# A change to a kernel

A Trainium2 kernel in Tile. Each change is traced through the code before it is run; then its result is given, and at the end why.

## The inputs

From the reference program:

~~~python
kernel_name = 'mk_adaln_d1_jaxref_r4_076eb0'
~~~

The reference program's inputs, by name, type and shape:

~~~text
L0_attn_hidden_states: float32 [2, 1024, 1024]
L0_attn_Wqkv: float32 [3072, 1024]
L0_attn_q_ln_w: float32 [1024]
L0_attn_q_ln_b: float32 [1024]
L0_attn_k_ln_w: float32 [1024]
L0_attn_k_ln_b: float32 [1024]
L0_attn_Wout: float32 [1024, 1024]
L0_ffn_Wg: float32 [2752, 1024]
L0_ffn_Wu: float32 [2752, 1024]
L0_ffn_Wd: float32 [1024, 2752]
L0_ffn_ag: float32 [2752]
L0_ffn_au: float32 [2752]
L0_ffn_ad: float32 [1024]
L0_c: float32 [2, 1024]
L0_wmod: float32 [1024, 6144]
~~~

## The kernel

This version passes the check below. Parts that the changes do not touch are left out, as marked.

~~~python
import itertools
from contextlib import ExitStack
import numpy as np
import concourse.bass as bass
import concourse.tile as tile
from concourse import mybir
from concourse.bass import ds, ts
from concourse.masks import make_identity
from concourse._compat import with_exitstack
FP = mybir.dt.float32
AF = mybir.ActivationFunctionType
ALU = mybir.AluOpType
PSUM = bass.MemoryType.PSUM
DRAM = bass.MemoryType.DRAM
P = 128
H = 32
HD = 32
# ... lines 18 to 50 left out
):
    nc = tc.nc
    B, S, D = x.shape
    INTER = wg_t.shape[1]
    KC = D // P
# ... lines 56 to 58 left out
    HALF = D // 2
    const = ctx.enter_context(tc.tile_pool(name="const", bufs=1))
    dram = ctx.enter_context(tc.tile_pool(name="dram", bufs=1, space=DRAM))
    x1_dram = [
        dram.tile([P, D], FP, tag=f"x1_{t}", name=f"x1_{t}") for t in range(B * NT)
    ]
    ident = const.tile([P, P], FP, name="ident")
    make_identity(nc, ident)
    ones = const.tile([P, P], FP, name="ones")
# ... lines 68 to 81 left out
        r0 = (h % 4) * HD
        nc.gpsimd.memset(qfac[r0 : r0 + HD, h // 4 : h // 4 + 1], -SCALE / SLOPES[h])
    R_QW = B * KC
    R_QB, R_KW, R_KB, R_AD = R_QW + KC, R_QW + 2 * KC, R_QW + 3 * KC, R_QW + 4 * KC
    R_AG = R_AD + KC
    R_AU = R_AG + NIC
    NR = R_AU + NIC
    vt = const.tile([P, NR], FP, name="vt")
    modt = const.tile([P, NMOD, KC, B], FP, name="modt")
    with tc.tile_pool(name="prep", bufs=1) as prep, tc.tile_pool(
        name="wmod", bufs=4
    ) as wmp, tc.tile_pool(name="prep_ps", bufs=6, space=PSUM) as pps, tc.tile_pool(
        name="prep_tp", bufs=1, space=PSUM
    ) as ptp:
        rows = prep.tile([P, P], FP, name="rows")
# ... lines 97 to 121 left out
        mrow = prep.tile([B, NMOD * D], FP, name="mrow")
# ... lines 123 to 145 left out
            sgn = prep.tile([P, KC, B], FP, tag="sgn", name=f"sgn{m}")
            nc.vector.tensor_scalar(sgn, modt[:, m], 0.0, 2.0, ALU.is_ge, ALU.mult)
            nc.vector.tensor_scalar_add(sgn, sgn, -1.0)
            mag = prep.tile([P, KC, B], FP, tag="mag", name=f"mag{m}")
# ... lines 150 to 154 left out
    def spread(dst, m, b, small, psum_tile):
        for k in range(KC):
            dg = small.tile([P, P], FP, tag="dg", name=f"dg_{m}_{b}_{k}")
            nc.vector.tensor_scalar_mul(dg, ident, modt[:, m, k, b : b + 1])
            nc.tensor.matmul(psum_tile[:, ts(k, P)], ones, dg, start=True, stop=True)
        nc.vector.tensor_copy(dst, psum_tile)
# ... lines 161 to 182 left out
    with tc.tile_pool(name="qkv", bufs=1) as qkvp:
        for b in range(B):
# ... lines 185 to 187 left out
            with tc.tile_pool(name="hT", bufs=1) as hp, tc.tile_pool(
                name="wq", bufs=12
            ) as wqp, tc.tile_pool(name="xin", bufs=2) as xp, tc.tile_pool(
                name="raw", bufs=2
            ) as rawp, tc.tile_pool(name="qsmall", bufs=4) as sm, tc.tile_pool(
                name="mm_ps", bufs=2, space=PSUM
            ) as mmp, tc.tile_pool(name="tp_ps", bufs=4, space=PSUM) as tpp:
# ... lines 195 to 207 left out
                def turn(part, t, raw):
                    dst, r_w, r_b = ((qT, R_QW, R_QB), (kT, R_KW, R_KB))[part]
                    transpose_affine(
                        lambda k: dst[:, k, ts(t, P)],
                        raw,
                        lambda k: vt[:, r_w + k : r_w + k + 1],
                        lambda k: vt[:, r_b + k : r_b + k + 1],
                        tpp,
                        f"qk{b}_{part}_{t}",
                    )
# ... lines 218 to 243 left out
            with tc.tile_pool(name="wo", bufs=1) as wop, tc.tile_pool(
                name="att", bufs=3
            ) as ap_, tc.tile_pool(name="tok", bufs=2) as tkp, tc.tile_pool(
                name="asmall", bufs=4
            ) as sm, tc.tile_pool(name="sc_ps", bufs=2, space=PSUM) as scp, tc.tile_pool(
                name="pt_ps", bufs=2, space=PSUM
            ) as ptp, tc.tile_pool(name="av_ps", bufs=2, space=PSUM) as avp:
# ... lines 251 to 258 left out
                        ao = tkp.tile([P, D], FP, tag="ao", name=f"ao_{b}_{qt}")
                        sums = sm.tile([P, H], FP, tag="sums", name=f"sums_{b}_{qt}")
# ... lines 261 to 351 left out
    with tc.tile_pool(name="ffn", bufs=1) as fp, tc.tile_pool(name="fsmall", bufs=3) as sm:
        x2 = [fp.tile([P, D], FP, tag=f"x2_{t}", name=f"x2_{t}") for t in range(B * NT)]
        h2T = [fp.tile([P, KC, 512], FP, tag=f"h2T_{g}", name=f"h2T_{g}") for g in range(B * S // 512)]
        gb = [fp.tile([P, D], FP, tag=f"gb{b}", name=f"gb{b}") for b in range(B)]
        with tc.tile_pool(name="xn", bufs=2) as xp, tc.tile_pool(
            name="tp2_ps", bufs=4, space=PSUM
        ) as tpp, tc.tile_pool(name="gb_ps", bufs=1, space=PSUM) as gbp:
            for b in range(B):
                gps = gbp.tile([P, D], FP, tag="gps", name=f"gbps_{b}")
# ... lines 361 to 374 left out
        with tc.tile_pool(name="wgu", bufs=2) as wp, tc.tile_pool(
            name="wd", bufs=2
        ) as wdp, tc.tile_pool(name="act", bufs=3) as acp, tc.tile_pool(
            name="gu_ps", bufs=2, space=PSUM
        ) as gup, tc.tile_pool(name="dn_ps", bufs=4, space=PSUM) as dnp:
# ... lines 380 to 390 left out
            pending = None
            for i in range(NIC):
# ... lines 393 to 408 left out
                for tb in range(B * S // 512):
# ... lines 410 to 428 left out
                    pending = (i, n, tb, act, wds[tb * 512 // S])
# ... lines 430 to 450 left out
):
    nc = tc.nc
    B, S, D = x.shape
    INTER = wg_t.shape[1]
    KC = D // P
    NT = S // P
    NIC = (INTER + P - 1) // P
    NMOD = wmod.shape[1] // D
    HALF = D // 2
    QB = 512
# ... lines 461 to 463 left out
    const = work.enter_context(tc.tile_pool(name="const", bufs=1))
    dram = ctx.enter_context(tc.tile_pool(name="dram", bufs=1, space=DRAM))
    x1_dram = [
        dram.tile([P, D], FP, tag=f"x1_{t}", name=f"x1_{t}") for t in range(B * NT)
    ]
    hop_dram = [
        [dram.tile([P, 7, KC // 2, P], FP, tag=f"hop_{b}_{j}", name=f"hop_{b}_{j}") for j in range(NT // 2)]
        for b in range(B)
    ]
    qk_dram = [
        [dram.tile([P, KC, S], FP, tag=f"qk_{b}_{r}", name=f"qk_{b}_{r}") for r in range(2)]
        for b in range(B)
    ]
    v_dram = [dram.tile([P, NT, D], FP, tag=f"v_{b}", name=f"v_{b}") for b in range(B)]
    ao_dram = [
        [dram.tile([P, KC, QB], FP, tag=f"ao_{b}_{qb}", name=f"ao_{b}_{qb}") for qb in range(S // QB)]
        for b in range(B)
    ]
    wt_dram = [
        dram.tile([P, 4, KC // 2, HALF], FP, tag=f"wt_{r}", name=f"wt_{r}") for r in range(4)
    ]
    sum_dram, rec_dram = (
        [
            [dram.tile([H, QB], FP, tag=f"{n}_{b}_{qb}", name=f"{n}_{b}_{qb}") for qb in range(S // QB)]
            for b in range(B)
# ... lines 489 to 494 stand in the diff
    NJ = NT // 2
    h2_dram = [
        [dram.tile([P, KC, 2, P], FP, tag=f"h2_{b}_{j}", name=f"h2_{b}_{j}") for j in range(NJ)]
        for b in range(B)
    ]
    bop_dram = {
        o: dram.tile([P, 7, NJ, 2, P], FP, tag=f"bop_{o}", name=f"bop_{o}") for o in OUTER
    }
    wd_dram = {
        o: dram.tile([P, NSB, 2, HALF], FP, tag=f"wdop_{o}", name=f"wdop_{o}")
        for o in ("T1", "T2", "T3", "T4")
    }
    AOUT = ("A11", "A12", "S2", "S1", "S3", "S4", "A22")
    act_dram = {
        q: dram.tile([P, NSB, 2, 2, HALF], FP, tag=f"act_{q}", name=f"act_{q}") for q in AOUT
    }
    rest_dram = [
        dram.tile([P, B, NJ, 2, P], FP, tag=f"actr_{r}", name=f"actr_{r}") for r in range(2)
    ]
    ident = const.tile([P, P], FP, name="ident")
    make_identity(nc, ident)
    ones = const.tile([P, P], FP, name="ones")
# ... lines 517 to 520 left out
    with tc.tile_pool(name="kwp", bufs=1) as kwp:
        for span, e, h0, h1 in ((128, 7, 0, 4), (256, 6, 4, 8), (QB, 4, 8, H)):
# ... lines 523 to 534 left out
    R_QW = B * KC
    R_QB, R_KW, R_KB, R_AD = R_QW + KC, R_QW + 2 * KC, R_QW + 3 * KC, R_QW + 4 * KC
    R_AG = R_AD + KC
    R_AU = R_AG + NIC
    NR = R_AU + NIC
    vt = const.tile([P, NR], FP, name="vt")
    modt = const.tile([P, NMOD, KC, B], FP, name="modt")
    MC = 32
    sc = const.tile([P, KC, MC], FP, name="sc")
    nc.gpsimd.memset(sc, 0.0)
    GC = 4 * 512
    def mod_product(ps, wm, k, n0):
        for n in range(2):
            tc.keep_in_program_order(
                nc.tensor.matmul(
                    ps[ts(n0 + n, MC), :], sc[:, k, :], wm[:, ts(n, 512)],
# ... lines 551 to 557 stand in the diff
            nc.tensor.transpose(psum_tile[:, r, :], mrow[:, ts(r, P)], ident)
        nc.vector.tensor_copy(
            modt[:, 2 * g : 2 * g + 2].rearrange("p m (h r) b -> p (m h) r b", r=4),
            psum_tile.rearrange("p r (n c) -> p n r c", c=MC)[:, :, :, 0:B],
        )
# ... lines 563 to 580 stand in the diff
        tc.keep_in_program_order(eng.dma_start(wm, wmod[ts(k, P), ds(g * GC + n0 * 512, 1024)]))
        return wm
    early = ctx.enter_context(ExitStack())
    qpools = [
        early.enter_context(tc.tile_pool(name=n, bufs=k))
        for n, k in (("a", 2), ("w", 1), ("raw", 4), ("part", 1), ("qs", 1), ("xin", 2), ("qsmall", 2))
    ]
    with tc.tile_pool(name="prep", bufs=1) as prep, tc.tile_pool(
        name="wmod", bufs=2 * KC
    ) as wmp, tc.tile_pool(name="prep_ps", bufs=1, space=PSUM) as pps:
# ... lines 591 to 609 left out
        rows = prep.tile([P, P], FP, name="rows")
        nc.vector.memset(rows, 0.0)
        for r, v in ((R_QW, q_ln_w), (R_QB, q_ln_b), (R_KW, k_ln_w), (R_KB, k_ln_b), (R_AD, ad)):
            nc.scalar.dma_start(rows[r : r + KC, :], v.rearrange("(k p) -> k p", p=P))
        full = INTER // P
        rest = INTER - full * P
        for r, v, at in ((R_AG, ag, 0), (R_AU, au, 64)):
            nc.scalar.dma_start(
                rows[r : r + full, :], v[0 : full * P].rearrange("(k p) -> k p", p=P)
            )
            if rest:
                nc.scalar.dma_start(
                    rows[r + full : r + full + 1, at : at + rest], v[full * P : INTER].rearrange("(o p) -> o p", o=1)
                )
        vps = pps.tile([P, P], FP, name="vps")
# ... lines 625 to 638 stand in the diff
        for m, t in enumerate(tiles):
            st = small.tile([P, 2, 6], FP, tag=f"st{m}", name=f"st_{nm}_{m}")
            for j in range(2):
                nc.vector.bn_stats(st[:, j, :], t[:, ts(j, HALF)])
            nc.vector.bn_aggr(mv[:, m, :], st)
        ve = small.tile([P, n], FP, tag="ve", name=f"ve_{nm}")
        nc.vector.tensor_scalar_add(ve, mv[:, :, 1], EPS)
        lv = small.tile([P, n], FP, tag="lv", name=f"lv_{nm}")
        nc.scalar.activation(lv, mv[:, :, 1], AF.Ln, bias=eps_t)
        rstd = small.tile([P, n], FP, tag="rstd", name=f"rstd_{nm}")
        nc.scalar.activation(rstd, lv, AF.Exp, scale=-0.5)
        fix = small.tile([P, n], FP, tag="fix", name=f"fix_{nm}")
# ... lines 651 to 659 left out
    TURN = 0.6
# ... lines 661 to 663 left out
    def matmul(*args, **kw_):
        return in_order(nc.tensor.matmul(*args, **kw_))
    def transpose(*args, **kw_):
        return in_order(nc.tensor.transpose(*args, **kw_))
    class Banks:
# ... lines 669 to 677 left out
        def turn(self):
            self.seen = self.made
            self.nt = (self.nt + 1) % len(self.others)
            return self.others[self.nt]
    SEVEN = (
        ("x", "A11", "B11", "P1"), ("y", "A12", "B21", "P2"), ("x", "S2", "T2", "U2"),
        ("y", "S1", "T1", "P5"), ("x", "S3", "T3", "U3"), ("y", "S4", "B22", "P53"),
        ("x", "A22", "T4", "U6"),
# ... lines 686 to 688 left out
    SLOT = {q: i for i, q in enumerate(("A11", "A12", "S3", "A22", "S1", "S2", "S4"))}
    def sums_a(a, e0, e1):
        v = {q: a[:, i] for q, i in SLOT.items()}
        e0.tensor_add(v["S1"], v["S3"], v["A22"])
# ... lines 693 to 705 stand in the diff
        if not made:
            nc.gpsimd.tensor_sub(bt["T1"], bt["T3"], bt["B11"])
# ... lines 708 to 716 stand in the diff
        for c_, qa, qb_, q in SEVEN:
            bank = x if c_ == "x" else y
            first = q in ("P1", "P2", "P5")
            for j in range(KC // 2):
                matmul(
                    bank, a(qa, j), bt[qb_][:, j, :],
# ... lines 723 to 729 stand in the diff
            yield from between(q)
    def turned(tile_, t_bank, dst, mul, add, g, shared=True):
        tp = t_bank.rearrange("p (j c) -> p j c", j=4)
        for j in range(4):
            transpose(tp[:, j, :], tile_[:, ts(4 * g + j, P)], ident)
        for j in range(4):
            k = 4 * g + j
            if j % 2 == 0 or not shared:
                nc.vector.tensor_scalar(dst(k), tp[:, j, :], mul(k), add(k), ALU.mult, ALU.add)
            else:
                nc.scalar.activation(dst(k), tp[:, j, :], AF.Identity, scale=mul(k), bias=add(k))
    def column(t, r):
        return lambda k: t[:, r + k : r + k + 1]
    class Todo:
# ... lines 744 to 747 left out
        def run(self, n, all_=False):
            for _ in range(min(n, len(self.list))):
                if not all_ and not self.banks.fresh():
                    return
                self.list.pop(0)(self.banks.turn())
                yield TURN
        def places(self, q0, n):
            order = [q for _, _, _, q in SEVEN]
            def between(q):
                if order.index(q) >= q0:
                    yield from self.run(n)
            return between
    def tokens(b, j, todo, ap_, xp, sm):
# ... lines 761 to 767 left out
        for m in range(2):
            for g in range(2):
                def go(bank, m=m, g=g):
                    q = (("A11", "A12"), ("S3", "A22"))[m][g]
                    turned(
                        xs[m], bank, lambda k: a[:, SLOT[q], k % 4, :],
                        lambda k: modt[:, 1, k, b : b + 1], lambda k: modt[:, 0, k, b : b + 1], g,
                    )
                    if (m, g) == (1, 1):
                        sums_a(a, nc.vector, nc.gpsimd)
                        nc.sync.dma_start(hop_dram[b][j], a)
# ... lines 779 to 781 left out
    def projections(b, pools, banks, places, extra=None):
        ap_, wp_, rawp, partp, qsp, xp, sm = pools
        todo = Todo(banks)
        made = {}
        if b == 0:
            made[0] = tokens(b, 0, todo, ap_, xp, sm)
        for part in range(3):
            bt = weights_b(wp_, wqkv_t[:, ts(part, D)], f"{b}_{part}", wt_dram[part], b > 0)
            for j in range(NT // 2):
# ... lines 791 to 807 left out
                def read(q, bank):
# ... lines 809 to 813 left out
                    dst = raws[m][:, ts(n, HALF)]
# ... lines 815 to 832 left out
                for m in range(2):
                    for g in range(2):
                        def go(bank, m=m, g=g, raws=raws, qs=qs, r_w=r_w, r_b=r_b, part=part, j=j):
                            turned(
                                raws[m], bank, lambda k: qs[:, k, m, :], column(vt, r_w), column(vt, r_b), g, b == 0
                            )
                            if (m, g) == (1, 1):
                                nc.sync.dma_start(
                                    qk_dram[b][part][:, :, ds(2 * j * P, 2 * P)],
                                    qs.rearrange("p k m t -> p k (m t)"),
                                )
# ... lines 844 to 857 left out
    def attention(pools, adders, banks):
# ... lines 859 to 874 left out
        def scores(b, qb, k, jb):
            qc, kc, _ = chunks[b, qb, k]
            y0 = max(qb * QB, jb * P)
# ... lines 878 to 882 left out
            for half in (1, 0):
# ... lines 884 to 888 left out
                for g in range(2):
                    r0 = (2 * half + g) * HD
# ... lines 891 to 915 left out
        def weigh(b, qb, k, jb, ps):
            y0 = max(qb * QB, jb * P)
# ... lines 918 to 929 left out
            if jb == last:
                ao = rsp.tile([P, QB], FP, tag="ao", name=f"aot_{b}_{k}_{qb}")
                nc.scalar.copy(ao, acc[0])
                nc.sync.dma_start(ao_dram[b][qb][:, k, :], ao)
            if jb:
                for half in range(2):
                    dst = acc[1][half][:, :, ds(off, n)]
                    adders[b](half, jb).tensor_add(dst, dst, ps[half][:, :, 0:n])
        def settle(b, qb, k, ps):
            sm = banks.turn()
# ... lines 940 to 962 left out
        for i, u in enumerate(UNITS + [None] * (LAG + 2)):
# ... lines 964 to 969 left out
            if i >= LAG and queue:
                b, qb, k, jb, ps = queue.pop(0)
# ... lines 972 to 991 left out
        for _ in dense:
            pass
    def alone(dense):
        for _ in dense:
            pass
# ... lines 997 to 1008 left out
    def down_weights(i, pool):
# ... lines 1010 to 1014 left out
        B11, B12, B21, B22 = (w[:, 2 * kh : 2 * kh + 2, n] for kh, n in ((0, 0), (0, 1), (1, 0), (1, 1)))
# ... lines 1016 to 1022 left out
    def out_weights(i, pool):
        w = pool.tile([P, 5, HALF], FP, tag="wos", name=f"wos_{i}")
        for kh in range(2):
            nc.sync.dma_start(w[:, 2 * kh : 2 * kh + 2], wout_t[ds((kh * 4 + i) * P, P), :].rearrange("p (n e) -> p n e", n=2))
# ... lines 1027 to 1031 left out
            nc.sync.dma_start(wt_dram[3][:, r, i], w[:, at])
    def down_operand(o, l, c):
        if o in wd_dram:
            return wd_dram[o][:, :, l, ts(c, 256)]
# ... lines 1036 to 1083 stand in the diff
                nc.sync.dma_start(xr, x[b, ts(qts[m], P), :])
                xs.append(xr)
            part_t = {}
            def read(q, bank):
                if q in ("P1", "U2", "P5"):
                    part_t[q] = partp.tile([P, 512], FP, tag=q, name=f"o{q}_{b}_{j}")
                    nc.scalar.copy(part_t[q], bank)
                    return
                m, n = QUAD[q]
                yg = partp.tile([P, 512], FP, tag=f"yg{n}", name=f"yg_{q}_{b}_{j}")
                if q == "U6":
                    nc.vector.tensor_mul(yg, ga[:, ts(n, HALF)], bank)
                else:
# ... lines 1097 to 1103 stand in the diff
            xn = []
            for m in range(2):
                t_ = tkp.tile([P, D], FP, tag="xn", name=f"xn_{b}_{qts[m]}", bufs=2)
                xn.append(t_)
            normalize(xs, xn, sm, f"f{b}_{j}")
            h2 = keep(b, j)
            for m in range(2):
                for g in range(2):
                    def go(bank, m=m, g=g, xn=xn, h2=h2, j=j):
                        turned(
                            xn[m], bank, lambda k: h2[:, k, m, :],
                            lambda k: modt[:, 4, k, b : b + 1], lambda k: modt[:, 3, k, b : b + 1], g, False,
                        )
                        if (m, g) == (1, 1):
                            nc.sync.dma_start(h2_dram[b][j], h2)
                            if b == 0:
# ... lines 1120 to 1131 stand in the diff
        nc.vector.tensor_sub(t1, lo1, t1)
        nc.vector.tensor_sub(t2, hi1, t1)
        nc.gpsimd.tensor_sub(t3, hi1, lo1)
        nc.gpsimd.tensor_sub(t4, t4, t2)
        for o, v, eng in (
            ("T2", t2, nc.vector), ("T1", t1, nc.vector), ("T3", t3, nc.gpsimd),
            ("B22", hi1, nc.vector), ("T4", t4, nc.gpsimd),
# ... lines 1139 to 1145 stand in the diff
        return nc.gpsimd if half and jb % 2 else nc.vector
    def rest_weights(pool):
        w = [pool.tile([P, KC, P], FP, name=f"restw{r}") for r in range(3)]
        (r0, n0), (r1, n1) = REST
        nc.gpsimd.memset(w[2], 0.0)
        for dst, src_, r, n in (
            (w[0], wg_t, r0, n0), (w[1], wu_t, r0, n0),
            (w[2][:, :, 0:n1], wg_t, r1, n1), (w[2][:, :, 64 : 64 + n1], wu_t, r1, n1),
# ... lines 1154 to 1169 stand in the diff
                for k in range(KC):
                    matmul(bank, rest_w[r][:, k, :], hl[:, k, :], start=(k == 0), stop=(k == KC - 1))
                ps.append(bank)
                yield 3.4
            sg = pool.tile([P, 2, 256], FP, tag="rsg", name=f"rsg_{b}_{j}")
            ac = pool.tile([P, 2, 256], FP, tag="rac", name=f"rac_{b}_{j}")
            nc.scalar.activation(sg[:, 0], ps[0], AF.Silu, scale=vt[:, R_AG + ib : R_AG + ib + 1])
            nc.scalar.activation(
                sg[64 : 64 + n1, 1], ps[2][0:n1], AF.Silu, scale=vt[0:n1, R_AG + ib + 1 : R_AG + ib + 2]
            )
            nc.vector.scalar_tensor_tensor(
                ac[:, 0], ps[1], vt[:, R_AU + ib : R_AU + ib + 1], sg[:, 0], ALU.mult, ALU.mult
            )
            nc.vector.scalar_tensor_tensor(
                ac[64 : 64 + n1, 1], ps[2][64 : 64 + n1],
                vt[64 : 64 + n1, R_AU + ib + 1 : R_AU + ib + 2], sg[64 : 64 + n1, 1], ALU.mult, ALU.mult,
            )
            nc.sync.dma_start(rest_dram[0][:, b, j], ac[:, 0].rearrange("p (h t) -> p h t", h=2))
            nc.sync.dma_start(
                rest_dram[1][0:n1, b, j], ac[64 : 64 + n1, 1].rearrange("p (h t) -> p h t", h=2)
            )
    def in_range(pool, psp):
# ... lines 1192 to 1196 left out
        lows = psp.tile([P, 512], FP, tag="rp", name="lows")[0:1, 0:P]
        transpose(lows, low, ident)
# ... lines 1199 to 1204 left out
    bankp = late_pools.enter_context(tc.tile_pool(name="bank", bufs=1, space=PSUM, side="right"))
    three = [bankp.tile([P, 512], FP, tag=f"bank{i}", name=f"bank{i}") for i in range(3)]
    with ExitStack() as st:
        five = st.enter_context(tc.tile_pool(name="five", bufs=1, space=PSUM))
        wmr = st.enter_context(tc.tile_pool(name="wmr", bufs=4))
# ... lines 1210 to 1215 stand in the diff
        pieces = [(g, k, n0) for k in range(KC) for g in sums for n0 in (0, 2)]
        AHEAD = 3
        loaded = [mod_load(wmr, nc.sync, *pieces[i]) for i in range(AHEAD)]
        left = list(range(len(pieces)))
        def late(todo, n):
            for i in left[:n]:
                def go(bank, i=i):
                    g, k, n0 = pieces[i]
                    if i + AHEAD < len(pieces):
                        loaded.append(mod_load(wmr, nc.sync, *pieces[i + AHEAD]))
                    mod_product(sums[g], loaded.pop(0), k, n0)
                todo.add(go)
            del left[:n]
        def extra(todo, n):
            if n in (1, 2, 5, 6):
                out_weights((1, 2, 5, 6).index(n), wosp)
            if n in (5, 7, 8, 9):
# ... lines 1233 to 1243 stand in the diff
            if us == "mark":
                break
        banks.others = banks.others[0:1]
        banks.nt = 0
    att = ctx.enter_context(ExitStack())
    apools = [
        att.enter_context(tc.tile_pool(name=n, bufs=k, side="right"))
        for n, k in (("chunk", 2), ("prob", 6), ("rs", 1))
    ] + [
        att.enter_context(tc.tile_pool(name=n, bufs=k, space=PSUM))
# ... lines 1254 to 1257 left out
    kept = {}
    right = {}
    def keep(b, j):
        pool, tag = (right["rest"], f"kept{j % 2}") if b == 1 and j >= NJ - 2 else (right["hb"], "h2")
        kept[b, j] = pool.tile([P, KC, 2, P], FP, tag=tag, name=f"h2t_{b}_{j}")
        return kept[b, j]
    out_args = []
    def dense_work():
        yield from dense0
        yield from projections(1, qpools, banks, 1)
        early.close()
        hbp = right["hb"] = ost.enter_context(tc.tile_pool(name="hb", bufs=1))
        wop = ost.enter_context(tc.tile_pool(name="wo", bufs=1))
        opools = [
            ost.enter_context(tc.tile_pool(name=n, bufs=k))
# ... lines 1273 to 1281 stand in the diff
    ]
# ... lines 1283 to 1307 stand in the diff
    STAGES = (
        ("A11", "B11", None, "X"), ("A12", "B21", "X", "C"), ("S2", "T2", "X", "X"),
        ("S1", "T1", None, "Z"), ("S3", "T3", "X", "X"), ("S4", "B22", "T", "T"),
        ("A22", "T4", "X", "X"),
    )
    CHAIN = tuple((c_, qa, qb_, q) for c_, qa, qb_, q in SEVEN)
    def merge(q, bank, to, frm, part_t, pool, nm):
        if q in ("P1", "U2", "P5"):
            m, n = {"P1": (0, 0), "U2": (0, 1), "P5": (1, 1)}[q]
            part_t[q] = pool.tile(list(bank.shape), FP, tag=f"{nm[0]}{q}", name=f"{nm}_{q}")
            if frm is None:
                nc.scalar.copy(part_t[q], bank)
# ... lines 1320 to 1329 left out
    with ExitStack() as ff:
        ffp = [ff.enter_context(tc.tile_pool(name="ff_b", bufs=4, space=PSUM, side="right"))]
        turns = [0]
        def ffbank(nm):
            turns[0] += 1
            return ffp[(turns[0] - 1) // 4 % 2].tile([P, 512], FP, tag="ff", name=nm)
        with ExitStack() as gu:
            def open_(name, bufs=1):
                return gu.enter_context(tc.tile_pool(name=name, bufs=bufs))
# ... lines 1339 to 1343 left out
                        W[mat][q] = (wlp if q == "A22" else wap if q[0] == "A" else wbp).tile(
                            [P, 4, 2, P], FP, tag=f"{mat}{q}", name=f"w{mat}{q}_{s}"
                        )
# ... lines 1347 to 1358 left out
                    nc.gpsimd.tensor_add(o["S1"], o["S3"], o["A22"])
                    nc.gpsimd.tensor_sub(o["S2"], o["S1"], o["A11"])
                    nc.gpsimd.tensor_sub(o["S3"], o["A11"], o["S3"])
                    nc.gpsimd.tensor_sub(o["S4"], o["A12"], o["S2"])
            def gate_inner(W, s, n_):
                ins = {}
                for mat in ("g", "u"):
                    v = W[mat][STAGES[n_][0]].rearrange("p (q c) l f -> p q c l f", q=2)
                    a11, a12, a21, a22 = v[:, 0, :, 0], v[:, 1, :, 0], v[:, 0, :, 1], v[:, 1, :, 1]
                    si = wip.tile([P, 4, 2, P], FP, tag=f"si{mat}", name=f"si{mat}_{s}_{n_}")
                    nc.gpsimd.tensor_add(si[:, 0], a21, a22)
                    nc.gpsimd.tensor_sub(si[:, 1], si[:, 0], a11)
                    nc.gpsimd.tensor_sub(si[:, 2], a11, a21)
                    nc.gpsimd.tensor_sub(si[:, 3], a12, si[:, 1])
                    ins[mat] = dict(
                        A11=a11, A12=a12, A22=a22, S1=si[:, 0], S2=si[:, 1], S3=si[:, 2], S4=si[:, 3]
                    )
                return ins
            def moving(s, n_, i):
                qb_ = CHAIN[i][2]
                bt = bsp.tile([P, NJ, 2, P], FP, tag="bt", name=f"bt_{s}_{n_}_{i}")
                nc.sync.dma_start(bt, bop_dram[STAGES[n_][1]][:, INNER.index(qb_)])
                return bt
# ... lines 1382 to 1397 stand in the diff
                gate_sums(W)
                res = {}
                def result(mat, x_):
                    if (mat, x_) not in res:
                        res[mat, x_] = {"X": rxp, "C": rcp}.get(x_, rzp).tile(
                            [P, 2, 2, 512], FP, tag=f"{mat}{x_}", name=f"{mat}{x_}_{s}",
                            bufs=2 if (mat, x_) == ("u", "X") else None,
                        )
                    return res[mat, x_]
                def final(x_, m, q):
                    g, u = res["g", x_], res["u", x_]
# ... lines 1409 to 1414 left out
                    if q != "A21":
                        nc.sync.dma_start(act_dram[q][:, s], u)
                for n_, (oa, ob, frm, to) in enumerate(STAGES):
# ... lines 1418 to 1420 left out
                    bank = {
                        (mat, c_): ffbank(f"{mat}{c_}_{s}_{n_}")
                        for mat in ("g", "u")
                        for c_ in ("x", "y")
                    }
                    part = {"g": {}, "u": {}}
                    tiles = {
                        mat: (None if frm is None else result(mat, frm), result(mat, to)) for mat in ("g", "u")
# ... lines 1429 to 1434 stand in the diff
                                nc.tensor.matmul(
                                    ps.rearrange("p (j t) -> p j t", j=NJ), ins[mat][qa][:, c2, :], bt[:, :, c2, :],
                                    start=(q in ("P1", "P2", "P5") and c2 == 0), stop=(c2 == 1),
                                    skip_group_check=True,
                                )
                            f_, t_ = tiles[mat]
                            merge(
                                q, ps, lambda m, n: t_[:, m, n, :],
                                None if f_ is None else (lambda m, n: f_[:, m, n, :]),
# ... lines 1444 to 1453 left out
                    elif oa == "S3":
                        for mat in ("g", "u"):
                            nc.gpsimd.tensor_add(res[mat, "Z"], res[mat, "X"], res[mat, "Z"])
                        final("Z", 1, "A22")
                    elif oa == "S4":
                        final("T", 0, "A21")
                    elif oa == "A22":
                        final("X", 1, "A12")
                a11, a12, a21, a22 = (res["u", x_] for x_ in ("C", "X", "T", "Z"))
                for l in range(2):
# ... lines 1464 to 1482 stand in the diff
            ra = [dlp.tile([P, B, NJ, 2, P], FP, name=f"ra{r}") for r in range(2)]
            rw = [dlp.tile([P, D], FP, name=f"rw{r}") for r in range(2)]
            for b in range(B):
                gb.append(dlp.tile([P, D], FP, name=f"gb{b}"))
            res = {}
            def finish(x_, b, n, i):
                c_ = res[x_, i]
                for th in range(2):
                    ps = ffbank(f"dr_{x_}_{i}_{th}")
                    for r, (_, rows_) in enumerate(REST):
                        nc.tensor.matmul(
                            ps, ra[r][0:rows_, b, i, th, :], rw[r][0:rows_, ts(n, HALF)],
# ... lines 1495 to 1502 left out
            for n_, (oa, ob, frm, to) in enumerate(STAGES):
# ... lines 1504 to 1509 left out
                nc.vector.tensor_sub(wt["T1"], wt["B12"], wt["B11"])
                nc.vector.tensor_sub(wt["T2"], wt["B22"], wt["T1"])
                nc.gpsimd.tensor_sub(wt["T3"], wt["B22"], wt["B12"])
                nc.gpsimd.tensor_sub(wt["T4"], wt["B21"], wt["T2"])
                for i in range(NJ):
# ... lines 1515 to 1519 left out
                    a11, a12, a21, a22 = v[:, :, 0, 0], v[:, :, 1, 0], v[:, :, 0, 1], v[:, :, 1, 1]
# ... lines 1521 to 1526 left out
                    bank = {
# ... lines 1528 to 1533 left out
                    for c_, qa, qb_, q in CHAIN:
                        for s in range(NSB):
                            nc.tensor.matmul(
                                bank[c_], ins[qa][:, s, :], wt[qb_][:, s, :],
# ... lines 1538 to 1540 left out
                        merge(
                            q, bank[c_], lambda m, n: t_[:, m, ts(n, 256)],
                            None if f_ is None else (lambda m, n: f_[:, m, ts(n, 256)]),
                            part, dpp, f"d_{n_}_{i}",
                        )
                    if oa == "A12":
                        if i == 0:
                            for r, (r0, rows_) in enumerate(REST):
# ... lines 1549 to 1557 stand in the diff
                        nc.gpsimd.tensor_add(res["T", i], res["X", i], res["Z", i])
                    elif oa == "S3":
                        nc.gpsimd.tensor_add(res["Z", i], res["X", i], res["Z", i])
                        finish("Z", 1, 1, i)
                    elif oa == "S4":
                        finish("T", 0, 1, i)
                    elif oa == "A22":
# ... lines 1565 to 1589 left out
def kernel(**inputs):
# ... lines 1591 to 1594 left out
    for name, transposed in _INS:
# ... lines 1596 to 1598 left out
        args.append(
            nc.dram_tensor(
# ... lines 1601 to 1604 left out
    args.append(nc.dram_tensor("out_0_dram", shape, FP, kind="ExternalOutput").ap())
# ... lines 1606 to 1609 left out
~~~

## The check

Each version is built for the chip and then run in the instruction-level simulator with its race detector on. The run must end, and the outputs must be finite and agree with the reference within bounds. A version can fail by a data race, a semaphore race, a deadlock, NaN or inf, wrong values, a read of memory that it has not written, or a refusal by the build. The simulator fills memory that was never written with NaN and refuses most reads of bytes that still belong to an earlier tile. Tile gives a tile its slot at its first write; tiles of one tag take their slots in the order in which the code first writes them, while other ready work may be reordered; a deadlock over slots is found when the kernel is built. The race detector takes semaphore waits and drains, with what follows from them, as order. Queue order serves between TensorE's matmuls and transposes, except in the row-tile case below; on another engine it does not order a compute instruction's write after an earlier compute instruction's read, whatever the distance. It also counts as data races, when nothing orders them, two engines on one PSUM bank and 32-partition quadrant, reads included; two matmuls from different row tiles of one tiling mode into one bank and quadrant; and two Pool instructions in which different Q7 cores both read or both write the same 16 partitions, the cores being counted from each operand's start partition. A wait on an engine's compute instruction covers its earlier compute instructions. Most reads of SBUF or PSUM bytes last written under another tensor's name are refused, padding included.

## Change 1, to the kernel above

~~~diff
--- before.py
+++ after.py
@@ -489,6 +489,7 @@
         ]
         for n in ("sum", "rec")
     )
+    gate_dram = {m: dram.tile([B, D], FP, tag=f"gate_{m}", name=f"gate_{m}") for m in (2, 5)}
     NSB = INTER // (4 * P)
     REST = [(r, min(P, INTER - r)) for r in range(NSB * 4 * P, INTER, P)]
     assert len(REST) == 2 and REST[0][1] == P and REST[1][1] <= 64 and B == 2
@@ -551,7 +552,7 @@
                     start=(k == 0), stop=(k == KC - 1),
                 )
             )
-    def mod_vectors(g, ps, pool, psum_tile):
+    def mod_vectors(g, ps, pool, psum_tile, adrow=None):
         mrow = pool.tile([P, 512], FP, tag="mrow", name=f"mrow_{g}")
         nc.vector.tensor_copy(mrow, ps)
         for r in range(4):
@@ -563,18 +564,20 @@
         for m in (2 * g, 2 * g + 1):
             if m in (1, 4):
                 nc.vector.tensor_scalar_add(modt[:, m], modt[:, m], 1.0)
-            if m in (2, 5):
-                sgn = pool.tile([P, KC, B], FP, tag="sgn", name=f"sgn{m}")
-                nc.vector.tensor_scalar(sgn, modt[:, m], 0.0, 2.0, ALU.is_ge, ALU.mult)
+            if m in gate_dram:
+                r0 = (m - 2 * g) * 2 * MC
+                row = mrow[r0 : r0 + 2 * MC, :]
+                sgn = pool.tile([P, 512], FP, tag="sgn", name=f"sgn{m}")[r0 : r0 + 2 * MC, :]
+                nc.vector.tensor_scalar(sgn, row, 0.0, 2.0, ALU.is_ge, ALU.mult)
                 nc.vector.tensor_scalar_add(sgn, sgn, -1.0)
-                mag = pool.tile([P, KC, B], FP, tag="mag", name=f"mag{m}")
-                nc.vector.tensor_mul(mag, sgn, modt[:, m])
-                nc.vector.tensor_scalar_max(mag, mag, 0.25)
-                nc.vector.tensor_mul(modt[:, m], sgn, mag)
-            if m == 5:
-                for b in range(B):
-                    nc.vector.tensor_mul(
-                        modt[:, 5, :, b], modt[:, 5, :, b], vt[:, R_AD : R_AD + KC]
+                nc.vector.tensor_mul(row, sgn, row)
+                nc.vector.tensor_scalar_max(row, row, 0.25)
+                nc.vector.tensor_mul(row, sgn, row)
+                if m == 5:
+                    nc.vector.tensor_mul(row, row, adrow[r0 : r0 + 2 * MC, :])
+                for n in range(2):
+                    nc.sync.dma_start(
+                        gate_dram[m][:, ts(n, 512)], mrow[r0 + n * MC : r0 + n * MC + B, :]
                     )
     def mod_load(pool, eng, g, k, n0):
         wm = pool.tile([P, 1024], FP, tag="wm", name=f"wm_{g}_{k}_{n0}")
@@ -625,14 +628,6 @@
         nc.tensor.transpose(vps, rows, ident)
         nc.vector.tensor_copy(vt, vps[:, 0:NR])
         nc.vector.tensor_scalar_mul(vt[:, R_QW : R_QB + KC], vt[:, R_QW : R_QB + KC], SCALE)
-    def spread(dst, m, b, small, psum_tile, ks=None):
-        for j, k in enumerate(range(KC) if ks is None else ks):
-            dg = small.tile([P, P], FP, tag="dg", name=f"dg_{m}_{b}_{k}")
-            nc.vector.tensor_scalar_mul(dg, ident, modt[:, m, k, b : b + 1])
-            tc.keep_in_program_order(
-                nc.tensor.matmul(psum_tile[:, ts(j, P)], ones, dg, start=True, stop=True)
-            )
-        nc.vector.tensor_copy(dst, psum_tile)
     def normalize(tiles, outs, small, nm):
         n = len(tiles)
         mv = small.tile([P, n, 2], FP, tag="mv", name=f"mv_{nm}")
@@ -693,13 +688,18 @@
         e0.tensor_sub(v["S2"], v["S1"], v["A11"])
         e1.tensor_sub(v["S3"], v["A11"], v["S3"])
         e1.tensor_sub(v["S4"], v["A12"], v["S2"])
-    def weights_b(pool, w, nm, sums=None, made=False):
+    def weights_b(pool, w, nm, sums, made):
         bt = {
             q: pool.tile([P, KC // 2, HALF], FP, tag=f"w{q}", name=f"w{q}_{nm}")
             for q in ("B11", "B21", "T3", "B22", "T1", "T2", "T4")
         }
-        for q, kh, n in (("B11", 0, 0), ("B21", 1, 0), ("T3", 0, 1), ("B22", 1, 1)):
-            if q != "T3" or not made:
+        blocks = {"B11": (0, 0), "B21": (1, 0), "T3": (0, 1), "B22": (1, 1)}
+        parts = {"T4": 0, "T1": 1, "T2": 2, "T3": 3}
+        for q in ("B11", "B21", "T2", "T1", "T3", "B22", "T4") if made else blocks:
+            if made and q in parts:
+                nc.sync.dma_start(bt[q], sums[:, parts[q]])
+            else:
+                kh, n = blocks[q]
                 nc.sync.dma_start(
                     bt[q], w[ds(kh * D // 2, D // 2), ds(n * HALF, HALF)].rearrange("(k p) f -> p k f", p=P)
                 )
@@ -708,9 +708,9 @@
             nc.vector.tensor_sub(bt["T2"], bt["B22"], bt["T1"])
             nc.gpsimd.tensor_sub(bt["T3"], bt["B22"], bt["T3"])
             nc.gpsimd.tensor_sub(bt["T4"], bt["B21"], bt["T2"])
-        if sums is not None:
-            for r, q in ((2, "T2"), (1, "T1"), (3, "T3"), (0, "T4")):
-                nc.sync.dma_start(*((bt[q], sums[:, r]) if made else (sums[:, r], bt[q])))
+        if not made:
+            for q in ("T2", "T1", "T3", "T4"):
+                nc.sync.dma_start(sums[:, parts[q]], bt[q])
         return bt
     def seven(a, bt, banks, read, between, grain):
         x, y = banks.pair()
@@ -723,7 +723,9 @@
                     start=(first and j == 0), stop=(j == KC // 2 - 1), skip_group_check=True,
                 )
                 if j % grain == grain - 1 and j < KC // 2 - 1:
+                    banks.made += 1
                     yield grain * MM
+                    yield from between(q)
             read(q, bank)
             banks.made += 1
             yield grain * MM
@@ -1036,48 +1038,46 @@
         kh, n = {"B11": (0, 0), "B21": (1, 0), "B22": (1, 1)}[o]
         rows_ = wd_t[0 : NSB * 4 * P, :].rearrange("(s m l p) e -> m l p s e", m=2, l=2, p=P)
         return rows_[kh, l][:, :, ds(n * HALF + c * 256, 256)]
+    def operand(b, j, ap_):
+        qb, y0 = 2 * j * P // QB, 2 * j * P % QB
+        rb = ap_.tile([P, KC, 2 * P], FP, tag="rb", name=f"rb_{b}_{j}")
+        for g in range(4):
+            nc.sync.dma_start(
+                rb[ts(g, HD)],
+                rec_dram[b][qb].rearrange("(k g) q -> g k q", g=4)[g][:, ds(y0, 2 * P)].partition_broadcast(HD),
+            )
+        a = {
+            q: ap_.tile(
+                [P, KC // 2, P], FP, tag=q, name=f"ao{q}_{b}_{j}",
+                bufs=2 if q in ("A21", "A22") else None,
+            )
+            for q in ("A11", "A12", "A21", "A22", "S1", "S2", "S4")
+        }
+        for m, kh, q, eng in (
+            (0, 0, "A11", nc.vector), (0, 1, "A12", nc.gpsimd), (1, 1, "A22", nc.vector), (1, 0, "A21", nc.gpsimd),
+        ):
+            nc.sync.dma_start(a[q], ao_dram[b][qb][:, ds(kh * 4, 4), ds(y0 + m * P, P)])
+            eng.tensor_mul(a[q], a[q], rb[:, ds(kh * 4, 4), ts(m, P)])
+        nc.vector.tensor_add(a["S1"], a["A21"], a["A22"])
+        nc.vector.tensor_sub(a["S2"], a["S1"], a["A11"])
+        a["S3"] = a["A21"]
+        nc.gpsimd.tensor_sub(a["S3"], a["A11"], a["A21"])
+        nc.gpsimd.tensor_sub(a["S4"], a["A12"], a["S2"])
+        return a
     gates = {}
-    def output(b, js, pools, banks, bt, todo, keep):
+    def output(b, js, pools, banks, bt, todo, keep, made={}):
         gap_, ap_, tkp, partp, hbp, sm = pools
         while (b, 2 * js[0] * P // QB) not in settled:
             yield None
         if b not in gates:
             gates[b] = gap_.tile([P, D], FP, tag="ga", name=f"ga_{b}")
-            for n in range(2):
-                spread(gates[b][:, ts(n, HALF)], 2, b, sm, banks.turn(), range(4 * n, 4 * n + 4))
-                yield TURN
+            nc.sync.dma_start(gates[b], gate_dram[2][b].partition_broadcast(P))
         ga = gates[b]
-        def operand(j):
-            qb, y0 = 2 * j * P // QB, 2 * j * P % QB
-            rb = ap_.tile([P, KC, 2 * P], FP, tag="rb", name=f"rb_{b}_{j}")
-            for g in range(4):
-                nc.sync.dma_start(
-                    rb[ts(g, HD)],
-                    rec_dram[b][qb].rearrange("(k g) q -> g k q", g=4)[g][:, ds(y0, 2 * P)].partition_broadcast(HD),
-                )
-            a = {
-                q: ap_.tile(
-                    [P, KC // 2, P], FP, tag=q, name=f"ao{q}_{b}_{j}",
-                    bufs=2 if q in ("A21", "A22") else None,
-                )
-                for q in ("A11", "A12", "A21", "A22", "S1", "S2", "S4")
-            }
-            for m, kh, q, eng in (
-                (1, 1, "A22", nc.vector), (1, 0, "A21", nc.gpsimd), (0, 0, "A11", nc.vector), (0, 1, "A12", nc.gpsimd),
-            ):
-                nc.sync.dma_start(a[q], ao_dram[b][qb][:, ds(kh * 4, 4), ds(y0 + m * P, P)])
-                eng.tensor_mul(a[q], a[q], rb[:, ds(kh * 4, 4), ts(m, P)])
-            nc.vector.tensor_add(a["S1"], a["A21"], a["A22"])
-            nc.vector.tensor_sub(a["S2"], a["S1"], a["A11"])
-            a["S3"] = a["A21"]
-            nc.gpsimd.tensor_sub(a["S3"], a["A11"], a["A21"])
-            nc.gpsimd.tensor_sub(a["S4"], a["A12"], a["S2"])
-            return a
         for j in js:
             while (b, 2 * j * P // QB) not in settled:
                 yield None
             qts = (2 * j, 2 * j + 1)
-            a = operand(j)
+            a = made.get((b, j)) or operand(b, j, ap_)
             xs = []
             for m in range(2):
                 xr = tkp.tile([P, D], FP, tag="xr", name=f"xr_{b}_{qts[m]}")
@@ -1097,7 +1097,7 @@
                     nc.vector.tensor_add(yg, part_t[MATE[q]], bank)
                     nc.gpsimd.tensor_mul(yg, yg, ga[:, ts(n, HALF)])
                 nc.gpsimd.tensor_add(xs[m][:, ts(n, HALF)], xs[m][:, ts(n, HALF)], yg)
-            yield from seven(lambda q, i: a[q][:, i, :], bt, banks, read, todo.places(2, 1), 2)
+            yield from seven(lambda q, i: a[q][:, i, :], bt, banks, read, todo.places(1, 1), 2)
             yield from todo.run(len(todo.list), True)
             for m in range(2):
                 nc.sync.dma_start(x1_dram[b * NT + qts[m]], xs[m])
@@ -1120,12 +1120,7 @@
                                 inner_b("B11", h2[:, 0 : KC // 2], j, hbp, nc.vector)
                                 inner_b("B21", h2[:, KC // 2 :], j, hbp, nc.vector)
                     todo.add(go)
-    def second_batch(j, pool, h1=None):
-        h0 = pool.tile([P, KC, 2, P], FP, tag="hl", name=f"h0_{j}", bufs=2)
-        if h1 is None:
-            h1 = pool.tile([P, KC, 2, P], FP, tag=f"kept{j % 2}", name=f"h1_{j}")
-            nc.sync.dma_start(h1, h2_dram[1][j])
-        nc.sync.dma_start(h0, h2_dram[0][j])
+    def second_batch(j, pool, h0, h1):
         oo = pool.tile([P, 2, KC // 2, 2, P], FP, tag="oo", name=f"oo_{j}")
         t1, t4, lo1, hi1 = h0[:, 0 : KC // 2], h0[:, KC // 2 :], h1[:, 0 : KC // 2], h1[:, KC // 2 :]
         t2, t3 = oo[:, 0], oo[:, 1]
@@ -1139,7 +1134,7 @@
         ):
             inner_b(o, v, j, pool, eng)
     OUT_US = 112.0
-    LEAD, DENSE0, DENSE1 = 16.0, 370.0, 160.0
+    LEAD, DENSE0, DENSE1 = 16.0, 370.0, 136.0
     def halves(half, jb):
         return (nc.vector, nc.gpsimd)[half]
     def mostly(half, jb):
@@ -1154,16 +1149,11 @@
         ):
             nc.sync.dma_start(dst, src_[:, ds(r, n)].rearrange("(k p) f -> p k f", p=P))
         return w
-    def rest_rows(pairs, rest_w, pool, psp, kept={}):
+    def rest_rows(pairs, rest_w, pool, psp, tiles):
         n1 = REST[1][1]
         ib = 4 * NSB
         for b, j in pairs:
-            if (b, j) in kept:
-                hl = kept[b, j].rearrange("p k h t -> p k (h t)")
-            else:
-                hl = pool.tile([P, KC, 2, P], FP, tag="hl", name=f"hl_{b}_{j}", bufs=2)
-                nc.sync.dma_start(hl, h2_dram[b][j])
-                hl = hl.rearrange("p k h t -> p k (h t)")
+            hl = tiles[b, j].rearrange("p k h t -> p k (h t)")
             ps = []
             for r in range(3):
                 bank = psp.tile([P, 512], FP, tag="rp", name=f"rest_{b}_{j}_{r}")[:, 0:256]
@@ -1210,6 +1200,8 @@
         mrw = st.enter_context(tc.tile_pool(name="mrw", bufs=1))
         wosp = st.enter_context(tc.tile_pool(name="wos", bufs=1))
         nxp = st.enter_context(tc.tile_pool(name="next", bufs=1))
+        adrow = mrw.tile([P, 512], FP, name="adrow")
+        nc.gpsimd.memset(adrow, 1.0)
         more = [five.tile([P, 512], FP, tag=f"more{i}", name=f"more{i}") for i in range(5)]
         banks = Banks(three[0:2], three[2:3] + more[2:5])
         sums = {g: more[g - 1] for g in range(1, NMOD // 2)}
@@ -1233,11 +1225,17 @@
                 tokens(1, (5, 7, 8, 9).index(n), todo, nxp, nxp, qpools[-1])
             if 4 <= n < 9:
                 late(todo, 7)
+            if n == 4:
+                for b in range(B):
+                    for q in range(2):
+                        nc.sync.dma_start(adrow[64 + 32 * q + b, :], ad[ts(q, 512)])
             if n == 9:
                 assert not left
                 for g, ps in sums.items():
                     todo.add(
-                        lambda bank, g=g, ps=ps: mod_vectors(g, ps, mrw, bank.rearrange("p (r c) -> p r c", r=4))
+                        lambda bank, g=g, ps=ps: mod_vectors(
+                            g, ps, mrw, bank.rearrange("p (r c) -> p r c", r=4), adrow
+                        )
                     )
         dense0 = projections(0, qpools, banks, 2, extra)
         for us in dense0:
@@ -1273,9 +1271,10 @@
             for n, k in (("oga", 1), ("ao", 1), ("tok", 4), ("opart", 1))
         ]
         opools += [hbp, ost.enter_context(tc.tile_pool(name="osmall", bufs=2))]
+        made = {(0, 0): operand(0, 0, opools[1])}
         bt = weights_b(wop, wout_t, "o", wt_dram[3], True)
         out_args.extend((opools, banks, bt, Todo(banks), keep))
-        yield from output(0, range(NJ), *out_args)
+        yield from output(0, range(NJ), *out_args, made)
         yield from output(1, range(NJ // 2), *out_args)
     att_us = [
         sum(2 * unit_us(*u) for u in UNITS if u[0] == b) + 1.2 * len(GROUPS) / B for b in range(B)
@@ -1283,25 +1282,41 @@
     def share(a):
         if a < att_us[0]:
             return LEAD + DENSE0 * a / (0.98 * att_us[0])
-        return LEAD + DENSE0 + DENSE1 * (a - att_us[0]) / att_us[1]
+        return LEAD + DENSE0 + DENSE1 * max(a - att_us[0] - 8.0, 0.0) / (att_us[1] - 8.0)
     together(attention(apools, (halves, mostly), banks), dense_work(), share)
     att.close()
     opools, _, bt, todo, _ = out_args
     rest_st = ctx.enter_context(ExitStack())
     rest_pool = right["rest"] = rest_st.enter_context(tc.tile_pool(name="rest", bufs=1, side="right"))
     rps = rest_st.enter_context(tc.tile_pool(name="rest_ps", bufs=4, space=PSUM))
+    def fetch(b, j):
+        kept[b, j] = rest_pool.tile(
+            [P, KC, 2, P], FP, tag=f"kept{j % 2}" if b else "hl", name=f"hl_{b}_{j}", bufs=1 if b else 2
+        )
+        nc.sync.dma_start(kept[b, j], h2_dram[b][j])
+    fetch(0, 0)
     rest_w = rest_weights(rest_pool)
-    late_rows = ((1, NJ - 2), (1, NJ - 1))
-    def rows(pairs):
-        return rest_rows(pairs, rest_w, rest_pool, rps, {k: v for k, v in kept.items() if k in late_rows})
+    fetch(1, 0)
+    fetch(0, 1)
+    def rows(*pairs):
+        return rest_rows(pairs, rest_w, rest_pool, rps, kept)
+    def second(j):
+        second_batch(j, rest_pool, kept[0, j], kept[1, j])
     def alternate(att, dense, att_us, dense_us):
         together(att, dense, lambda a: dense_us * a / att_us)
-    alone(rows([(0, 0), (0, 1)]))
+    alternate(rows((0, 0), (1, 0)), todo.run(len(todo.list), True), 20.6, 6.0)
+    fetch(1, 1)
+    second(0)
     in_range(rest_pool, rps)
-    alternate(rows([(0, 2)]), output(1, range(NJ // 2, NJ), *out_args), 10.3, OUT_US / 2)
-    alone(rows([(0, 3), (1, 0)]))
-    alternate(rows([(1, 1)]), todo.run(len(todo.list), True), 10.3, 3.0)
-    alone(rows(late_rows))
+    def between():
+        yield from rows((0, 1), (1, 1))
+        second(1)
+    alternate(between(), output(1, range(NJ // 2, NJ), *out_args), 20.6, 0.6 * OUT_US / 2)
+    fetch(0, 2)
+    fetch(0, 3)
+    alternate(rows((0, 2), (1, 2)), todo.run(len(todo.list), True), 20.6, 6.0)
+    second(2)
+    alone(rows((0, 3), (1, 3)))
     ost.close()
     late_pools.close()
     pinned[0] = False
@@ -1382,16 +1397,14 @@
             W = gate_weights(0)
             ins = gate_inner(W, 0, 0)
             bts = [moving(0, 0, i) for i in range(6)]
-            for j in (NJ - 2, NJ - 1):
-                second_batch(j, rest_pool, kept[1, j])
-            for j in range(NJ - 2):
-                second_batch(j, rest_pool)
+            second(3)
             rest_st.close()
             ffp.append(ff.enter_context(tc.tile_pool(name="ff_a", bufs=4, space=PSUM)))
             ptp, rxp, rcp, rzp, asp, dwp = (
                 open_("fpart"), open_("resx"), open_("resc"), open_("resz"), open_("asum"), open_("wdsum")
             )
             slices = iter(range(4 * NSB))
+            pending = []
             for s in range(NSB):
                 if s:
                     W = gate_weights(s)
@@ -1429,6 +1442,8 @@
                     }
                     for e, (c_, qa, qb_, q) in enumerate(CHAIN):
                         bt = bts[e] if e < len(bts) else moving(s, n_, e)
+                        for _ in range(min(len(pending), 2 if e == 0 else 1)):
+                            pending.pop(0)()
                         for mat in ("g", "u"):
                             ps = bank[mat, c_]
                             for c2 in range(2):
@@ -1464,19 +1479,25 @@
                     sm_ = {
                         q: asp.tile([P, 2, 512], FP, tag=q, name=f"as{q}_{s}_{l}") for q in ("S1", "S2", "S4")
                     }
-                    nc.vector.tensor_add(sm_["S1"], a21[:, l], a22[:, l])
-                    nc.vector.tensor_sub(sm_["S2"], sm_["S1"], a11[:, l])
-                    nc.vector.tensor_sub(a21[:, l], a11[:, l], a21[:, l])
-                    nc.vector.tensor_sub(sm_["S4"], a12[:, l], sm_["S2"])
-                    for q, v in (*sm_.items(), ("S3", a21[:, l])):
-                        nc.sync.dma_start(act_dram[q][:, s, l], v)
+                    def go(q, op, dst, x_, y_, s=s, l=l):
+                        op(dst, x_, y_)
+                        nc.sync.dma_start(act_dram[q][:, s, l], dst)
+                    for q, op, dst, x_, y_ in (
+                        ("S1", nc.vector.tensor_add, sm_["S1"], a21[:, l], a22[:, l]),
+                        ("S2", nc.vector.tensor_sub, sm_["S2"], sm_["S1"], a11[:, l]),
+                        ("S3", nc.vector.tensor_sub, a21[:, l], a11[:, l], a21[:, l]),
+                        ("S4", nc.vector.tensor_sub, sm_["S4"], a12[:, l], sm_["S2"]),
+                    ):
+                        pending.append(lambda go=go, r=(q, op, dst, x_, y_): go(*r))
+            for p_ in pending:
+                p_()
         with tc.tile_pool(name="aq", bufs=2) as aqp, tc.tile_pool(name="wdq", bufs=1) as wdp, tc.tile_pool(
             name="wdt", bufs=1
         ) as wtp, tc.tile_pool(
             name="ais", bufs=2
         ) as aip, tc.tile_pool(name="dres", bufs=1) as drp, tc.tile_pool(
             name="dpart", bufs=1
-        ) as dpp, tc.tile_pool(name="fin", bufs=3) as fnp, tc.tile_pool(name="fsmall", bufs=2) as sm, tc.tile_pool(
+        ) as dpp, tc.tile_pool(name="fin", bufs=3) as fnp, tc.tile_pool(
             name="drest", bufs=1
         ) as dlp:
             gb = []
@@ -1549,9 +1570,7 @@
                                 nc.sync.dma_start(ra[r][0:rows_], rest_dram[r][0:rows_])
                                 nc.sync.dma_start(rw[r][0:rows_], wd_t[ds(r0, rows_), :])
                             for b in range(B):
-                                for n in range(2):
-                                    gps = ffbank(f"gbps_{b}_{n}")
-                                    spread(gb[b][:, ts(n, HALF)], 5, b, sm, gps, range(4 * n, 4 * n + 4))
+                                nc.sync.dma_start(gb[b], gate_dram[5][b].partition_broadcast(P))
                         finish("C", 0, 0, i)
                     elif oa == "S1":
                         res["T", i] = drp.tile([P, 2, HALF], FP, tag=f"T{i}", name=f"dT_{i}")
~~~

### Trace

**Step 1. The hunks, in order.**
- `gate_dram`: two DRAM tiles [B, D], tags gate_2 and gate_5.
- `mod_vectors`: sign and clamp now run on `mrow` (64 rows × 512) instead of `modt`. `sgn` becomes [P, 512], `mag` goes, rows are stored to `gate_dram`.
- `spread` removed.
- `weights_b`: load order, slots of `sums`.
- `seven`: extra `made` and `between` inside a product.
- `operand` hoisted, loads reordered; `output` takes `made` and loads `ga` by DMA; `places(1, 1)`.
- `second_batch` and `rest_rows` take given tiles.
- DENSE1 and `share` change.
- `adrow` in pool mrw, filled at n == 4.
- `fetch`/`rows`/`second` schedule, tags hl, kept0, kept1.
- `pending` defers the S1..S4 sums.
- `gb` by DMA; pool fsmall and four `ffbank` calls go.

**Step 2. Gate layout.** `mod_product` writes `ps[ts(n0 + n, MC), :]`, so 512-column block i of group g sits on partitions 32i.., row b within it. For m=2, g=1, r0=0: blocks at 0 and 32. For m=5, g=2, r0=64: blocks at 64 and 96. The stores take `mrow[r0 + n * MC : r0 + n * MC + B]` into columns 512n, which is [2, 512] on both sides. `adrow[64 + 32 * q + b, :]` receives `ad[ts(q, 512)]`: rows 64, 65, 96, 97, matching m=5. The formula is unchanged: sgn·max(sgn·v, 0.25), then ad.

**Step 3. Do the unused rows carry NaN?** `nc.gpsimd.memset(sc, 0.0)` makes columns B..31 of the stationary operand zero, so those rows hold zeros. `adrow` is set to 1.0 whole first. `sgn` is written and read on the same 64 rows. All Vector operands start at 0 or at 64 together, so the two-SBUF-input quadrant hazard in the Trainium skill's Vector page does not arise.

**Step 4. Does the in-place work spoil the transposes?** The transposes read `mrow` and stand earlier in the code; Tile orders the later Vector writes behind them. The next group's `mrow` takes the single slot after the DMAs out. `modt[:, 2]` and `modt[:, 5]` now stay raw, but their printed readers were only `spread` calls, which are gone.

**Step 5. Is `adrow` filled before use?** The DMAs are issued at n == 4, `mod_vectors` is queued at n == 9. The integer index names a single row; the destination is 512 elements and so is the source. Whether such an index keeps a partition entry is builder behaviour, though indexing `tile[0, :]` is ordinary usage. No fault is shown.

**Step 6. `weights_b`.** Not made: the loop walks `blocks`, loading B11, B21, raw T3, B22, and then computes as before. Stores go T2→2, T1→1, T3→3, T4→0, the old slots. Made: seven loads, three from `w` and four from `sums`. For "o", `wt_dram[3]` is filled by `out_weights`. Both printed callers pass five arguments.

**Step 7. `seven` with `between` inside a product.** For KC//2 = 4 and grain 2, j=1 triggers once. A todo may then transpose into `banks.turn()` while a group is open in x or y. Would its start clear the group's bits? The pair comes from `three[0:2]` and the others from `three[2:3] + more[2:5]`, later `others[0:1]`; the sums sit in more[0] and more[1]. Per the Trainium skill's PSUM page, `first_mm` clears only its own bank, so the open sums survive. `pair` and `fresh` are left out. Todos come from an earlier trip whose tiles are already written, so running them sooner reads nothing unwritten.

**Step 8. `operand(0, 0, …)` lacks the `settled` wait.** It reads `ao_dram[0][0]` and `rec_dram[0][0]`. If attention had not yet issued that settle, the read would hit unwritten DRAM. `together` paces dense work by `share`: 370 us over batch 0's attention plus LEAD. Before the call stands all of `projections(1)`: 3 × 4 sevens of 28 fp32 matmuls (336 in all) plus turns. By that pacing they likely end near batch 0's end. (0, 0) is the first of two causal query blocks if units ascend, as `output(0, range(NJ))` suggests, and is then settled long before. The order of UNITS is not printed; this remains the thinnest margin.

**Step 9. `made` afterwards.** `made.get((0, 0))` returns the dict; other j build their own. Tags have one slot (two for A21, A22), and j=1's first writes follow j=0's matmuls. The later call uses the empty default, never mutated. `ga` reads `gate_dram[2][b]`, written before pool mrw closed.

**Step 10. In-place `h0`.** `second_batch` overwrites kept[0, j] through t1 and t4. Does `rows` read it first each time? j=0: `rows((0,0),(1,0))`, then `second(0)`. j=1: both in `between()` in order. j=2: rows, then `second(2)`. j=3: `alone(rows(...))`, then `second(3)` later. Yes. The generator `between` defined here shadows nothing at that level.

**Step 11. Slots of hl and kept.** hl has two: (0,0), (0,1), then (0,2) after `second(0)` and (0,3) after `second(1)`, both earlier in the code. kept0: (1,0), then `keep(1,2)`, first written by todos in j=3's seven, after `second(0)`. kept1: (1,1), then `keep(1,3)`; its first write is in the todo run after `between()` has ended. No cycle.

**Step 12. Are fetched rows in DRAM?** h2_dram[1][0] is stored while j=1 of `output(1, range(2))` runs; h2_dram[1][1] by the todo drained in the first `alternate`, before `fetch(1, 1)`. Batch 0 is finished earlier. `together` ends with `for _ in dense: pass`, so `rows((1,3))` finds its tile written.

**Step 13. `pending`.** Each slice adds 8 closures. Next slice, n_=0: 2 at e=0, then 1 at e=1..6, which makes 8. So all are issued before n_=1 rewrites C and n_=3 Z and T; n_=0 writes X, and ("u","X") has bufs=2. The l=0 and l=1 `sm_` tiles share one slot per tag, but both exist only by name; l=1's S1 is first written after l=0's S2, S4 and stores. `go`, s, l and operands are bound by default values. The last eight are flushed by `for p_ in pending` before `gu` closes, ahead of the down stage's reads.

**Step 14. Down stage.** Removing four `ffbank` calls removes exactly one group of four, so grouping stays aligned and only the pool parity flips. `gb[b]` is loaded from gate_dram[5] before `finish("C", …)`. mrw grows by about 4 KiB; the total cannot be formed from the printed lines.

**Step 15. Weighing.** No printed line gives a fault. The riskiest new access is the unguarded `operand(0, 0, …)`, closed only by the pacing `LEAD + DENSE0 * a / (0.98 * att_us[0])`; next comes space in mrw. The forecast is a pass.

Verdict before the run: it passes the check (chance of passing: 75 in 100).

### Result

The version passed the check. It also gave the right result on a Trainium2 chip.

## Why change 1 passed

A near version produced NaN or inf:

~~~text
NonfiniteError: h2_1_1_117 has 262144 nan elements, 100%
~~~

From that version to this one:

~~~diff
--- before.py
+++ after.py
@@ -1297,6 +1297,6 @@
     fetch(0, 0)
     rest_w = rest_weights(rest_pool)
-    for b, j in ((1, 0), (0, 1), (1, 1)):
-        fetch(b, j)
+    fetch(1, 0)
+    fetch(0, 1)
     def rows(*pairs):
         return rest_rows(pairs, rest_w, rest_pool, rps, kept)
@@ -1305,5 +1305,6 @@
     def alternate(att, dense, att_us, dense_us):
         together(att, dense, lambda a: dense_us * a / att_us)
-    alone(rows((0, 0), (1, 0)))
+    alternate(rows((0, 0), (1, 0)), todo.run(len(todo.list), True), 20.6, 6.0)
+    fetch(1, 1)
     second(0)
     in_range(rest_pool, rps)
~~~

The easiest place to break was the DRAM load of `h2_dram[1][1]`. `output(1, range(NJ // 2), ...)` covers j = 0 and 1 (NJ is 4). The transposes of j=1 and `nc.sync.dma_start(h2_dram[b][j], h2)` are only queued by `todo.add(go)`. They run in the next j's product or when the list is emptied, so after attention they are still pending.

The near version ran `for b, j in ((1, 0), (0, 1), (1, 1)): fetch(b, j)` first, and its `todo` was emptied only later, inside `output(1, range(NJ // 2, NJ), ...)`. The load stood before the store in program order, so nothing held it back. The message names tile `h2_1_1` with all 262144 elements NaN, exactly 128·8·2·128: the whole tile was unwritten.

Here `alternate(rows((0, 0), (1, 0)), todo.run(len(todo.list), True), 20.6, 6.0)` issues the store, and `fetch(1, 1)` follows. `(1, 0)` and `(0, 1)` may stay early, since their stores precede. The kernel before the change loaded `h2_dram[1][1]` in `rows([(1, 1)])`, after the `alternate` with the second half of `output(1, ...)`. The deciding rule, that a load takes data only from a store already issued, follows from the code; the message shows the breach.

The trace in hindsight. Step 12 decided it: it has `h2_dram[1][1]` stored "by the todo drained in the first `alternate`, before `fetch(1, 1)`", which is what the near version lacked. Step 15 ranked the unguarded `operand(0, 0, …)` as riskiest; no run shows that one breaking. Step 8 rested on the unprinted order of `UNITS`, step 7 on the left-out `pair` and `fresh`, step 5 on how an integer index keeps its partition, step 14 on a space total that cannot be formed. The pass settles these for this version: block (0, 0) was settled in time, the row loads into `adrow` built, and space sufficed. The chip run gave the right result too.

To carry over. When a change hoists loads from a DRAM tile, check that the matching store has already been issued in program order. A store held in a queued closure counts only from the point where that queue is run.
